# A change to a kernel

A Trainium2 kernel in raw Bass. Each change is traced through the code before it is run; then its result is given, and at the end why.

## The inputs

From the reference program:

~~~python
kernel_name = 'mk_prb_d2_jaxref_r8_e28b7a'
~~~

The reference program's inputs, by name, type and shape:

~~~text
L0_attn_tokens: float32 [4, 1024, 128]
L0_attn_wq: float32 [8, 128, 64]
L0_attn_wk: float32 [8, 128, 64]
L0_attn_wv: float32 [8, 128, 64]
L0_attn_wo: float32 [8, 64, 128]
L0_attn_w_lr: float32 [128, 2]
L0_attn_w_target: float32 [128, 128]
L0_attn_w_gates: float32 [128, 8]
L0_attn_rms_w: float32 [128]
L0_ffn_W_r: float32 [128, 128]
L0_ffn_W_k: float32 [128, 128]
L0_ffn_W_v: float32 [128, 128]
L0_ffn_mu_r: float32 [128]
L0_ffn_mu_k: float32 [128]
L1_attn_W_in: float32 [128, 384]
L1_attn_W_ctrl: float32 [128, 136]
L1_attn_b_ctrl: float32 [136]
L1_attn_w_q: float32 [128, 1, 4]
L1_attn_w_k: float32 [128, 1, 4]
L1_attn_w_v: float32 [128, 1, 4]
L1_attn_W_out: float32 [128, 128]
L1_attn_b_out: float32 [128]
L1_attn_ramp_logit: float32 [128]
L1_ffn_w1: float32 [512, 128]
L1_ffn_b1: float32 [512]
L1_ffn_w2: float32 [128, 512]
L1_ffn_b2: float32 [128]
~~~

## The kernel

This version passes the check below. Parts that the changes do not touch are left out, as marked.

~~~python
from contextlib import ExitStack
import concourse.bass as bass
from concourse import mybir
ALU = mybir.AluOpType
ACT = mybir.ActivationFunctionType
AX = mybir.AxisListType
F32 = mybir.dt.float32
BF16 = mybir.dt.bfloat16
ds = bass.ds
P = 128
EPS_LN = 1e-5
EPS_RMS = 1.1920928955078125e-07
MASKED = -1e30
Z_MIN = -44.0
def build(nc, A, out):
    B, N, D = A["L0_attn_tokens"].shape
    H, _, E = A["L0_attn_wq"].shape
    NT = N // P
    TILES = B * NT
    QUADS = TILES // 4
    PAIRS = H // 2
    STEPS = B * PAIRS
    UNITS = 2 * NT
# ... lines 24 to 34 left out
    with ExitStack() as ctx:
        def sb(name, shape, dt=F32):
            return ctx.enter_context(nc.sbuf_tensor(name, shape, dt))
# ... lines 38 to 68 left out
        def S(name):
            name = shared.get(name, (name,))[0]
            if name not in sems:
                sems[name] = ctx.enter_context(nc.semaphore(name))
            return sems[name]
        ps_all = ctx.enter_context(nc.psum_tensor("ps_all", [P, 8, 512], F32))
        def bank(i, n=1):
            return ps_all[:, i, :] if n == 1 else ps_all[:, i:i + n, :].rearrange("p b n -> p (b n)")
        X = sb("X", [P, TILES, D])
        stats = sb("stats", [P, TILES, 6])
        mean = sb("mean", [P, TILES])
        var = sb("var", [P, TILES])
        ve = sb("ve", [P, TILES])
# ... lines 82 to 88 stand in the diff
        w_in = sb("w_in", [P, 3 * D])
        w_ctrl = sb("w_ctrl", [P, CT])
        w_out = sb("w_out", [P, D])
        b_ctrl = sb("b_ctrl", [P, CT])
# ... lines 93 to 108 left out
        def sb(name, shape, dt=F32):
            return l0.enter_context(nc.sbuf_tensor(name, shape, dt))
        wv_sb = sb("wv_sb", [P, H, E])
        wg_sb = sb("wg_sb", [P, H])
        rms_w = sb("rms_w", [P, 1])
        wqk = sb("wqk", [P, 2, 2 * E])
        wo_sb = sb("wo_sb", [P, PAIRS, D])
        w3 = sb("w3", [P, 3, D])
        w3T = sb("w3T", [P, 3, D])
        mu = sb("mu", [P, 4])
        TT = sb("TT", [P, B * N])
        V = sb("V", [P, TILES, H * E])
        G = sb("G", [P, TILES, H])
        Pbuf = sb("Pbuf", [P, 4, N])
        PT = sb("PT", [P, 2, N])
        Qp = sb("Qp", [P, 2, N])
        K = sb("K", [P, N])
        Vp = sb("Vp", [P, NT, 2 * E])
        OT = sb("OT", [P, N])
        R = sb("R", [P, 2, 512])
        Sx = sb("Sx", [P, 4, 2, E])
        nb = sb("nb", [P, UNITS])
        rs = sb("rs", [P, UNITS])
        rinv = sb("rinv", [P, UNITS])
        gs = sb("gs", [P, 4, 2])
# ... lines 134 to 140 stand in the diff
        tmk = Pbuf[:, 3, 0:512]
# ... lines 142 to 151 stand in the diff
        l0.close()
        sb = persistent
        xn1 = sb("xn1", [P, B, D])
        x1T = sb("x1T", [P, 512])
# ... lines 156 to 214 left out
        def _(sp):
            for b in range(B):
                sp.dma_start(X[:, b * NT:(b + 1) * NT, :], x_dram[:, b * NT:(b + 1) * NT, :]).then_inc(S("x_loaded"), 16)
            for i, name in enumerate(("W_r", "W_k", "W_v")):
                sp.dma_start(w3[:, i, :], A["L0_ffn_" + name]).then_inc(S("w3_loaded"), 16)
            sp.dma_start(mu[:, 0:1], A["L0_ffn_mu_r"].rearrange("(d a) -> d a", a=1)).then_inc(S("mu_loaded"), 16)
            sp.dma_start(mu[:, 2:3], A["L0_ffn_mu_k"].rearrange("(d a) -> d a", a=1)).then_inc(S("mu_loaded"), 16)
            sp.dma_start(rms_w[:, :], A["L0_attn_rms_w"].rearrange("(d a) -> d a", a=1)).then_inc(S("rms_loaded"), 16)
            sp.dma_start(wv_sb[:, :, :], A["L0_attn_wv"].rearrange("h d e -> d h e")).then_inc(S("wv_loaded"), 16)
            sp.dma_start(wg_sb[:, :], A["L0_attn_w_gates"]).then_inc(S("wv_loaded"), 16)
# ... lines 225 to 238 left out
            def load_qk(p):
                sp.dma_start(wqk[:, 0, :].rearrange("d (h e) -> d h e", h=2),
                             A["L0_attn_wq"][ds(p * 2, 2)].rearrange("h d e -> d h e")).then_inc(S("wqk_loaded"), 16)
                sp.dma_start(wqk[:, 1, :].rearrange("d (h e) -> d h e", h=2),
                             A["L0_attn_wk"][ds(p * 2, 2)].rearrange("h d e -> d h e")).then_inc(S("wqk_loaded"), 16)
            load_qk(0)
            with sp.Fori(0, STEPS) as n:
                nxt = sp.snap(((n + 1) % PAIRS))
                sp.wait_ge(S("proj_done"), n + 1)
                load_qk(nxt)
            sp.wait_ge(S("wqk_loaded"), 32 * (STEPS + 1))
            with sp.Fori(0, NT) as s:
                sp.wait_ge(S("res_ready"), s + 1)
                sp.dma_start(out_dram.rearrange("p (g t) d -> p g t d", g=B)[:, :, ds(s, 1), :].rearrange("p g a d -> p g (a d)"),
                             res[:, :, :]).then_inc(S("stored"), 16)
# ... lines 254 to 260 stand in the diff
            g.memset(xT[:, 0, 0:1], 0.0).then_inc(S("halo_zero"), 1)
            g.wait_ge(S("ident_zero"), 2)
            g.affine_select(out=ident[:, :], in_=ident[:, :], compare_op=ALU.not_equal, fill=1.0,
                            base=0, pattern=[[-1, P]], channel_multiplier=1).then_inc(S("ident_set"), 1)
            g.affine_select(out=causal[:, :], in_=causal[:, :], compare_op=ALU.is_ge, fill=MASKED,
                            base=0, pattern=[[-1, P]], channel_multiplier=1).then_inc(S("causal_set"), 1)
            g.wait_ge(S("ident_set"), 1)
            g.tensor_copy(identb[:, :], ident[:, :]).then_inc(S("causal_set"), 1)
            g.wait_ge(S("mu_loaded"), 32)
# ... lines 270 to 298 stand in the diff
                g.tensor_tensor(w12s[:, 0, t * D:(t + 1) * D], w12s[:, 0, t * D:(t + 1) * D],
                                alpha[:, t:t + 1].to_broadcast([P, D]), ALU.mult)
            g.tensor_tensor(w12s[:, 1, :], w12s[:, 1, :], alpha[:, FT:FT + 1].to_broadcast([P, FT * P]),
                            ALU.mult).then_inc(S("bin_step"), 1)
            g.wait_ge(S("bin_step"), 1)
            g.tensor_tensor(w12s[:, :, :], w12s[:, :, :], w12[:, :, :], ALU.subtract).then_inc(S("bin_step"), 1)
            g.wait_ge(S("bin_step"), 2)
            g.tensor_tensor(w12[:, :, :], w12[:, :, :], w12s[:, :, :], ALU.add).then_inc(S("bin_ready"), 1)
            g.wait_ge(S("x1_done"), 1 + STEPS)
# ... lines 308 to 313 left out
            g.memset(Tx[:, :, :], 0.0)
            g.memset(Px[:, :, :], 0.0)
            g.memset(Ax[:, :, :, :], 0.0)
            g.memset(St[:, :, :, :], 0.0)
# ... lines 318 to 327 stand in the diff
                    ins.then_inc(S(done), 1)
            def over(ap, shape, at):
                return ap.unsqueeze(at).to_broadcast(shape)
            G3 = [P, GH, SUB]
            G4 = [P, B, H1, SUB]
            def front_gates(s, p):
# ... lines 334 to 337 left out
                tt(gam_b[:, :, :].rearrange("p (g h) j -> p g h j", g=B), over(bt, G4, 3),
                   below.unsqueeze(1).unsqueeze(1).to_broadcast(G4), ALU.mult, "bm_ready")
# ... lines 340 to 345 left out
                tt(laX[:, :, :].rearrange("p g (h e) -> p g h e", h=H1), over(la, G4, 3),
                   ones[:, :].unsqueeze(1).unsqueeze(1).to_broadcast(G4), ALU.mult, "laX_ready")
# ... lines 348 to 371 left out
            with g.Fori(0, NT // 2 - 1) as i:
                front(i * 2 + 1, 1)
                front(i * 2 + 2, 0)
            front(NT - 1, 1)
        @block.scalar
        def _(act):
            act.wait_ge(S("w3_turned"), 1)
            act.activation(w3T[:, :, :], bank(0)[:, 0:384].rearrange("p (i d) -> p i d", i=3), ACT.Copy).then_inc(S("w3T_ready"), 1)
            act.wait_ge(S("w12_loaded"), 32)
            act.wait_ge(S("l1_loaded"), 16 * 15)
# ... lines 382 to 406 stand in the diff
                act.activation(Qp[64:128, 1, :], bank(0, 2)[64:128, :], ACT.Copy, scale=SCALE).then_inc(S("qk_act"), 1)
            act.wait_ge(S("q_zero"), 1)
            qk_evac(1)
            with act.Fori(0, STEPS) as n:
                for k in range(UNITS + 2):
                    if k < UNITS:
                        W = (k // 2 + 1) * P
                        if k >= 4:
                            act.wait_ge(S("PT_turned"), n * UNITS + (k - 3))
                        act.wait_ge(S("max_ready"), n * UNITS + (k + 1))
                        act.activation(Pbuf[:, k % 4, 0:W], bank(2 * (k % 2), 2)[:, 0:W], ACT.Exp,
                                       bias=nb[:, k:k + 1], accum_out=rs[:, k:k + 1]).then_inc(S("exp_done"), 1)
                    if k >= 2 and (k - 2) // 2 >= 4:
                        u = k - 2
                        W = (u // 2 + 1) * P
                        act.wait_ge(S("PT_turned"), n * UNITS + (u + 1))
                        act.wait_ge(S("pv_done"), n * UNITS + (u - 1))
                        act.activation(PT[:, u % 2, 512:W], bank(5)[:, 0:W - 512], ACT.Copy).then_inc(S("PT_hi"), 1)
                    if k in (10, UNITS + 1):
                        half = int(k != 10)
# ... lines 427 to 432 stand in the diff
                if after:
                    act.wait_ge(S(after), count(after, s))
                ins = act.activation(out, src, func, **kw)
                if done:
                    ins.then_inc(S(done), 1)
            def spread(s, dst, src, done, after):
                act.wait_ge(S(after), count(after, s))
                for q in range(NB):
                    r = slice(q * SUB, (q + 1) * SUB)
                    ins = act.activation(dst[r, :, q * SUB:(q + 1) * SUB], src[r, :, :], ACT.Copy)
                ins.then_inc(S(done), 1)
            def f_x1T(s):
                cp(s, x1T[:, :], bank(0), "x1T_ready", "xn1_turned")
                act.activation(qkv_in[:, :, :, 0:3].rearrange("p i g k -> p (i g) k"),
                               qkv_in[:, :, :, P:P + 3].rearrange("p i g k -> p (i g) k"), ACT.Copy).then_inc(S("halo_ready"), 1)
            def f_qkv(s):
                act.wait_ge(S("halo_ready"), count("halo_ready", s))
                for i in range(3):
                    act.wait_ge(S(f"qkv{i}_done"), count(f"qkv{i}_done", s))
                    act.activation(cy[:, i, :, :], bank(1 + i).rearrange("p (g t) -> p g t", g=B), ACT.Copy,
                                   scale=conv_w[:, i, 3:4])
                    act.activation(qkv_in[:, i, :, 3:], bank(1 + i).rearrange("p (g t) -> p g t", g=B),
                                   ACT.Copy).then_inc(S(f"qkv{i}_ready"), 1)
            def f_sigmoid_e(s):
                cp(s, sg[:, :, :], ctl[:, :, :], "sg_e", "ctl_ready", ACT.Exp, scale=-1.0)
# ... lines 458 to 540 left out
            with act.Fori(0, NT // 2 - 1) as i:
                round_of(i * 2, 0, True)
                round_of(i * 2 + 1, 1, True)
            round_of(NT - 2, 0, True)
            round_of(NT - 1, 1, False)
        @block.tensor
        def _(pe):
            pe.wait_ge(S("ident_set"), 1)
            pe.wait_ge(S("w3_loaded"), 48)
            for i in range(3):
                ins = pe.transpose(bank(0)[:, i * P:(i + 1) * P], w3[:, i, :], ident[:, :])
# ... lines 552 to 590 stand in the diff
                    ins = pe.matmul(bank(2 * c_first + c), wqk[:, c_first, :],
                                    TT[:, ds(b_next * N + c * 512, 512)], start=True, stop=True)
                return ins
            pe.wait_ge(S("V_ready"), TILES)
            pe.wait_ge(S("TT_ready"), QUADS)
            pe.wait_ge(S("x_ffn"), QUADS)
# ... lines 597 to 599 left out
            for c in (0, 1):
                for j in range(2):
                    ins = pe.matmul(bank(2 * c + j), wqk[:, c, :], TT[:, j * 512:(j + 1) * 512], start=True, stop=True)
            ins.then_inc(S("proj_done"), 1)
            with pe.Fori(0, STEPS) as n:
                nxt = pe.snap((n + 1) % STEPS)
                pr = pe.snap(n % PAIRS)
                for k in range(UNITS + 3):
                    if k < UNITS:
                        ib, hh = divmod(k, 2)
                        if k == 0:
                            pe.wait_ge(S("qk_act"), n + 1)
                            pe.wait_ge(S("qk_dve"), n + 1)
                        if k >= 2:
                            pe.wait_ge(S("exp_done"), n * UNITS + (k - 1))
# ... lines 615 to 622 left out
                        ins.then_inc(S("scores_done"), 1)
                    if k == UNITS:
                        pe.wait_ge(S("wqk_loaded"), n * 32 + 64)
                        pe.wait_ge(S("exp_done"), n * UNITS + (UNITS - 1))
                        project(nxt, 0)
                    if 2 <= k < UNITS + 2:
                        u = k - 2
                        if u == 0:
                            pe.wait_ge(S("x1_done"), n + 1)
                        else:
                            pe.wait_ge(S("PT_lo"), n * UNITS + u)
                            if u - 1 >= 8:
                                pe.wait_ge(S("PT_hi"), n * 8 + (u - 8))
                        pe.wait_ge(S("exp_done"), n * UNITS + (u + 1))
# ... lines 637 to 639 left out
                        ins.then_inc(S("PT_turned"), 1)
                    if k == UNITS + 1:
                        project(nxt, 1).then_inc(S("proj_done"), 1)
                    if k in (10, UNITS + 1):
                        half = int(k != 10)
                        pe.wait_ge(S("Sx_ready"), n * 2 + (half + 1))
                        if half:
                            pe.wait_ge(S("OT_ready"), n * 2 + 1)
# ... lines 648 to 651 left out
                    if 3 <= k:
# ... lines 653 to 657 left out
                        if u == 8:
                            pe.wait_ge(S("R_ready"), n * 2 + 1)
                        pe.wait_ge(S("PT_lo"), n * UNITS + (u + 1))
# ... lines 661 to 666 left out
                        ins.then_inc(S("pv_done"), 1)
                for ib in range(NT):
                    if ib % 4 == 0:
                        pe.wait_ge(S("OT_ready"), n * 2 + (ib // 4 + 1))
                    ins = pe.matmul(bank(4 + ib // 4)[:, (ib % 4) * P:(ib % 4 + 1) * P], OT[:, ib * P:(ib + 1) * P],
                                    wo_sb[:, ds(pr, 1), :].rearrange("p a d -> p (a d)"), start=True, stop=True)
                ins.then_inc(S("wo_done"), 1)
            pe.wait_ge(S("x1_done"), 1 + STEPS)
            pe.wait_ge(S("bin_ready"), 1)
            pe.wait_ge(S("qk_act"), STEPS + 1)
            pe.wait_ge(S("qk_dve"), STEPS + 1)
# ... lines 678 to 816 left out
            def round_of(s, p, ahead):
# ... lines 818 to 852 left out
                if ahead:
# ... lines 854 to 869 left out
            with pe.Fori(0, NT // 2 - 1) as i:
                round_of(i * 2, 0, True)
                round_of(i * 2 + 1, 1, True)
            round_of(NT - 2, 0, True)
            round_of(NT - 1, 1, False)
        @block.vector
# ... lines 876 to 882 stand in the diff
                v.wait_ge(S(name), 2)
                v.tensor_scalar(mean[:, :], mean[:, :], 0.5, None, ALU.mult)
# ... lines 885 to 890 stand in the diff
            v.tensor_reduce(alpha[:, FT:FT + 1], w12[:, 1, :], AX.X, ALU.add, apply_absolute_value=True).then_inc(S("alpha_sum"), 1)
            v.wait_ge(S("alpha_sum"), 1)
            v.tensor_scalar(alpha[:, 0:FT], alpha[:, 0:FT], 1.0 / D, None, ALU.mult).then_inc(S("alpha_ready"), 1)
            v.tensor_scalar(alpha[:, FT:FT + 1], alpha[:, FT:FT + 1], 1.0 / (FT * P), None, ALU.mult).then_inc(S("alpha_ready"), 1)
            v.wait_ge(S("sign_ready"), 3)
# ... lines 896 to 949 stand in the diff
            v.wait_ge(S("V_ready"), TILES)
            v.tensor_scalar(Vp[:, :, :], V[:, 0:NT, 0:2 * E], 1.0, None, ALU.mult).then_inc(S("Vp_ready"), 1)
            v.wait_ge(S("proj_done"), 1)
# ... lines 953 to 1009 stand in the diff
            RS = rstd[:, :].rearrange("p (g t) -> p g t", g=B)
            def wait(s, *names):
                for name in names:
                    v.wait_ge(S(name), count(name, s))
            def over(ap, shape, at):
                return ap.unsqueeze(at).to_broadcast(shape)
# ... lines 1016 to 1020 left out
            def f_xn(s):
                for g in range(B):
                    ins = v.tensor_scalar(xn1[:, g, :], XS[:, g, ds(s, 1), :].rearrange("p a d -> p (a d)"),
                                          MS[:, g, ds(s, 1)], RS[:, g, ds(s, 1)], ALU.subtract, ALU.mult)
                ins.then_inc(S("xn1_ready"), 1)
            def f_control(s):
                wait(s, "ctrl_done")
                for i in range(2):
                    ins = v.tensor_tensor(ctl[:, 2 * i:2 * i + 2, :], bank(i)[:, 0:2 * CT].rearrange("p (g c) -> p g c", g=2),
                                          over(b_ctrl[:, :], [P, 2, CT], 1), ALU.add)
                ins.then_inc(S("ctl_raw"), 1)
                wait(s, "ctl_raw")
                v.tensor_scalar(ctl[:, :, :], ctl[:, :, :], Z_MIN, None, ALU.max).then_inc(S("ctl_ready"), 1)
            def f_alpha(s):
                wait(s, "sg_ready")
                v.tensor_scalar(al[:, :, :], sg[:, :, 0:H1], 0.98, 0.01, ALU.mult, ALU.add).then_inc(S("al_ready"), 1)
            def f_conv(s, k):
                for i in range(3):
                    wait(s, f"qkv{i}_ready" if k == 2 else f"conv{i}_{k + 1}")
                    v.scalar_tensor_tensor(cy[:, i, :, :], qkv_in[:, i, :, k:k + P], conv_w[:, i, k:k + 1],
                                           cy[:, i, :, :], ALU.mult, ALU.add).then_inc(S(f"conv{i}_{k}"), 1)
            def f_clamp(s):
                for i in range(3):
                    wait(s, f"conv{i}_0")
                    v.tensor_scalar(ce[:, i, :, :], cy[:, i, :, :], Z_MIN, None, ALU.max).then_inc(S(f"conv{i}_done"), 1)
# ... lines 1046 to 1050 left out
            def f_residual(s, p):
                wait(s, "ffn_out")
                v.tensor_tensor(acc[:, p, :, :].unsqueeze(2), XS[:, :, ds(s, 1), :], bank(2).rearrange("p (g a d) -> p g a d", g=B, a=1),
                                ALU.add).then_inc(S("acc_ready"), 1)
                wait(s, "acc_ready")
                v.tensor_tensor(acc[:, p, :, :], acc[:, p, :, :], over(b2row[:, :], [P, B, D], 1), ALU.add).then_inc(S("acc2_ready"), 1)
            def refine(y, x, t, names, s, last):
# ... lines 1058 to 1062 left out
                v.scalar_tensor_tensor(y, t, 1.5, y, ALU.add, ALU.mult).then_inc(S(last), 1)
            def f_sums(s):
# ... lines 1065 to 1069 left out
                v.tensor_reduce(ss[:, :, :], sq[:, :, :, :].rearrange("p i g (h e) -> p i (g h) e", e=E1), AX.X, ALU.add).then_inc(S("ss_raw"), 1)
# ... lines 1071 to 1097 left out
            def b_pairs(s, p):
# ... lines 1099 to 1101 left out
                v.tensor_tensor(Tc[:, :, :], over(eye, G3, 1), Tc[:, :, :], ALU.subtract).then_inc(S("T0_ready"), 1)
                wait(s, "T0_ready")
                v.transpose(flat(Zc[:, 0, :, :]), flat(Tc[:, :, :])).then_inc(S("Z0_ready"), 1)
            def b_join(s, k):
                wait(s, f"ZY{k}_done")
                v.tensor_tensor(Zc[:, (k + 1) % 2, :, :], Zc[:, k % 2, :, :], bank(5).rearrange("p (g j) -> p g j", g=GH),
                                ALU.subtract).then_inc(S(f"Z{k + 1}_ready"), 1)
# ... lines 1109 to 1115 left out
            def b_pw(s, p):
                wait(s, "PW_done", "Qd_ready")
                pw = bank(4, 2).rearrange("p (g j) -> p g j", g=GH)
                v.tensor_tensor(Mo[:, :, :], Qd[:, p, :, :], pw[:, :, SUB:], ALU.subtract).then_inc(S("Mo_ready"), 1)
# ... lines 1120 to 1134 left out
            def b_state(s):
                wait(s, "St0_ready", "Bc_ready")
                for q in range(NB):
                    wait(s, f"AS{q}_done")
                    v.tensor_tensor(St[:, q + 1, :, :], bank(4)[:, 0:P].rearrange("p (g j) -> p g j", g=B),
                                    Bc[:, q, :, :], ALU.add).then_inc(S(f"St{q + 1}_ready"), 1)
# ... lines 1141 to 1145 left out
            def b_read_sums(s):
# ... lines 1147 to 1149 left out
                v.tensor_reduce(rss[:, :], rsq, AX.X, ALU.add).then_inc(S("rss_raw"), 1)
                wait(s, "rss_raw")
                v.tensor_scalar(rss[:, :], rss[:, :], 1.0 / E1, 1e-6, ALU.mult, ALU.add).then_inc(S("rss_ready"), 1)
# ... lines 1153 to 1157 left out
            def b_out(s, p):
                wait(s, "out_done")
                v.tensor_tensor(ao[:, :, :], bank(7).rearrange("p (g d) -> p g d", g=B), over(b_out_row, [P, B, D], 1),
                                ALU.add).then_inc(S("out_read"), 1)
# ... lines 1162 to 1166 left out
                v.tensor_tensor(res[:, :, :], acc[:, p, :, :], ao[:, :, :], ALU.add).then_inc(S("res_ready"), 1)
# ... lines 1168 to 1261 left out
~~~

## The check

Each version is built for the chip and then run in the instruction-level simulator with its race detector on. The run must end, and the outputs must be finite and agree with the reference within bounds. A version can fail by a data race, a semaphore race, a deadlock, NaN or inf, wrong values, a read of memory that it has not written, or a refusal by the build. The simulator fills memory that was never written with NaN and refuses most reads of bytes that still belong to an earlier tile. The race detector takes semaphore waits and drains, with what follows from them, as order. Queue order serves between TensorE's matmuls and transposes, except in the row-tile case below; on another engine it does not order a compute instruction's write after an earlier compute instruction's read, whatever the distance. It also counts as data races, when nothing orders them, two engines on one PSUM bank and 32-partition quadrant, reads included; two matmuls from different row tiles of one tiling mode into one bank and quadrant; and two Pool instructions in which different Q7 cores both read or both write the same 16 partitions, the cores being counted from each operand's start partition. A wait on an engine's compute instruction covers its earlier compute instructions. Most reads of SBUF or PSUM bytes last written under another tensor's name are refused, padding included.

## Change 1, to the kernel above

~~~diff
--- before.py
+++ after.py
@@ -82,7 +82,6 @@
         rstd = sb("rstd", [P, TILES])
         rms2 = sb("rms2", [P, TILES])
         rrms = sb("rrms", [P, TILES])
-        neg_half = sb("neg_half", [P, TILES])
         ident = sb("ident", [P, P])
         identb = sb("identb", [P, P], BF16)
         causal = sb("causal", [P, P], BF16)
@@ -134,7 +133,7 @@
         xn = Pbuf[:, 0, 0:512].rearrange("p (t d) -> p t d", t=4)
         tn = Pbuf[:, 0, 512:1024].rearrange("p (t d) -> p t d", t=4)
         xT = sb("xT", [P, 2, 1 + 512])
-        tS = Pbuf[:, 1, 0:512]
+        tS = sb("tS", [P, 2, 512])
         xr = Pbuf[:, 1, 512:1024]
         xk = Pbuf[:, 2, 0:512]
         tmr = Pbuf[:, 2, 512:1024]
@@ -142,10 +141,8 @@
         kr = Pbuf[:, 3, 512:1024]
         ka = PT[:, 0, 0:512]
         er = PT[:, 0, 512:1024]
-        rr = PT[:, 1, 0:512]
         fo = PT[:, 1, 512:1024]
-        eg = sb("eg", [P, 32])
-        rg = sb("rg", [P, 32])
+        eg = sb("eg", [P, 2, 32])
         w12 = sb("w12", [P, 2, 512])
         w12s = sb("w12s", [P, 2, 512])
         alpha = sb("alpha", [P, FT + 1])
@@ -254,7 +251,6 @@
             sp.wait_ge(S("stored"), 16 * (NT + 1))
         @block.gpsimd
         def _(g):
-            g.memset(neg_half[:, :], -0.5).then_inc(S("half_set"), 1)
             g.memset(ident[:, :], 0.0).then_inc(S("ident_zero"), 1)
             g.memset(causal[:, :], 0.0).then_inc(S("ident_zero"), 1)
             g.memset(Qp[:, :, :], 0.0).then_inc(S("q_zero"), 1)
@@ -270,29 +266,23 @@
             for c in (0, 2):
                 g.tensor_scalar(mu[:, c + 1:c + 2], mu[:, c:c + 1], -1.0, 1.0, ALU.mult, ALU.add).then_inc(S("mu_set"), 1)
             g.wait_ge(S("mu_set"), 2)
-            g.wait_ge(S("half_set"), 1)
-            g.wait_ge(S("stats_done"), 1)
-            g.tensor_scalar(ve[:, :], var[:, :], EPS_LN, None, ALU.add).then_inc(S("rstd_step"), 1)
-            g.wait_ge(S("rstd_step"), 1)
-            g.tensor_tensor(rstd[:, :], ve[:, :], neg_half[:, :], ALU.pow).then_inc(S("rstd_step"), 1)
-            g.wait_ge(S("rstd_step"), 2)
-            g.tensor_tensor(rms2[:, :], rstd[:, :], rstd[:, :], ALU.mult).then_inc(S("rstd_step"), 1)
-            g.wait_ge(S("rstd_step"), 3)
-            g.tensor_tensor(ve[:, :], rms2[:, :], var[:, :], ALU.mult).then_inc(S("rstd_step"), 1)
-            g.wait_ge(S("rstd_step"), 4)
-            g.tensor_scalar(rms2[:, :], ve[:, :], EPS_RMS, None, ALU.add).then_inc(S("rstd_step"), 1)
-            g.wait_ge(S("rstd_step"), 5)
-            g.tensor_tensor(rrms[:, :], rms2[:, :], neg_half[:, :], ALU.pow).then_inc(S("rstd_step"), 1)
-            with g.Fori(0, B) as b:
-                for qd in range(2):
-                    w = b * 2 + (qd + 1)
-                    g.wait_ge(S("xT_ready"), w)
-                    g.tensor_tensor(tmr, xT[:, qd, 0:512], mu[:, 1:2].to_broadcast([P, 512]), ALU.mult)
-                    g.tensor_tensor(tmk, xT[:, qd, 0:512], mu[:, 3:4].to_broadcast([P, 512]), ALU.mult).then_inc(S("shift_ready"), 1)
-                    g.wait_ge(S("tS_ready"), w)
-                    g.tensor_copy(TT[:, ds(b * N + qd * 512, 512)], tS).then_inc(S("TT_ready"), 1)
-                    g.wait_ge(S("kr_ready"), w)
-                    g.tensor_tensor(ka, kr, kr, ALU.mult).then_inc(S("ka_ready"), 1)
+            def shift(i, qd):
+                g.wait_ge(S("xT_ready"), i + 1)
+                g.tensor_tensor(tmr, xT[:, qd, 0:512], mu[:, 1:2].to_broadcast([P, 512]), ALU.mult)
+                g.tensor_tensor(tmk, xT[:, qd, 0:512], mu[:, 3:4].to_broadcast([P, 512]), ALU.mult).then_inc(S("shift_ready"), 1)
+                g.wait_ge(S("tS_ready"), i + 1)
+                g.tensor_copy(TT[:, ds(i * 512, 512)], tS[:, qd, :]).then_inc(S("TT_ready"), 1)
+            def group(i, qd, ahead=True):
+                g.wait_ge(S("kr_ready"), i + 1)
+                g.tensor_tensor(ka, kr, kr, ALU.mult).then_inc(S("ka_ready"), 1)
+                if ahead:
+                    shift(i + 1, 1 - qd)
+            shift(0, 0)
+            with g.Fori(0, B - 1) as b:
+                group(b * 2, 0)
+                group(b * 2 + 1, 1)
+            group(QUADS - 2, 0)
+            group(QUADS - 1, 1, False)
             g.wait_ge(S("sign_ready"), 3)
             g.wait_ge(S("alpha_ready"), 2)
             for t in range(FT):
@@ -318,10 +308,6 @@
             g.memset(res[:, :, :], 0.0).then_inc(S("stored"), 16)
             g.memset(gam_t[:, :, :], 0.0).then_inc(S("l1_zero"), 1)
             g.wait_ge(S("l1_zero"), 1)
-            g.wait_ge(S("stats_done"), 2)
-            g.tensor_scalar(ve[:, :], var[:, :], EPS_LN, None, ALU.add).then_inc(S("rstd_step"), 1)
-            g.wait_ge(S("rstd_step"), 7)
-            g.tensor_tensor(rstd[:, :], ve[:, :], neg_half[:, :], ALU.pow).then_inc(S("rstd_step"), 1)
             def tt(out, a, b, op, done=None):
                 ins = g.tensor_tensor(out, a, b, op)
                 if done:
@@ -382,25 +368,49 @@
             act.activation(w12s[:, 0, :], w12[:, 0, :], ACT.Sign).then_inc(S("sign_ready"), 1)
             act.activation(w12s[:, 1, :], w12[:, 1, :], ACT.Sign).then_inc(S("sign_ready"), 1)
             act.activation(ramp[:, :], ramp[:, :], ACT.Exp, scale=-1.0).then_inc(S("sign_ready"), 1)
+            def first_root(y, x, t, nth):
+                act.wait_ge(S("root_in"), nth)
+                act.activation(t, x, ACT.Ln).then_inc(S("root_log"), 1)
+                act.wait_ge(S("root_log"), nth)
+                act.activation(y, t, ACT.Exp, scale=-0.5).then_inc(S("root_exp"), 1)
+            first_root(rstd[:, :], ve[:, :], rms2[:, :], 1)
+            first_root(rrms[:, :], ve[:, :], rms2[:, :], 2)
             act.wait_ge(S("halo_zero"), 1)
-            with act.Fori(0, B) as b:
-                for qd in range(2):
-                    w = b * 2 + (qd + 1)
-                    act.wait_ge(S("xn_turned"), w)
-                    if qd == 1:
-                        act.wait_ge(S("xT_ready"), w - 1)
-                        act.activation(xT[:, 1, 0:1], xT[:, 0, 512:513], ACT.Copy)
-                    act.activation(xT[:, qd, 1:513], bank(0), ACT.Copy).then_inc(S("xT_ready"), 1)
-                    act.wait_ge(S("z_ready"), (b * 2 + qd) * 2 + 1)
-                    act.activation(eg[:, :], eg[:, :], ACT.Exp, scale=-1.0).then_inc(S("eg_ready"), 1)
-                    act.wait_ge(S("k_done"), w)
-                    act.activation(kr, bank(2), ACT.Relu).then_inc(S("kr_ready"), 1)
-                    act.wait_ge(S("z_ready"), (b * 2 + qd) * 2 + 2)
-                    act.activation(er, er, ACT.Exp, scale=-1.0).then_inc(S("er_ready"), 1)
-                    for t in range(4):
-                        act.wait_ge(S("v_done"), (b * 2 + qd) * 4 + (t + 1))
-                        act.activation(V[:, ds((b * 2 + qd) * 4 + t, 1), :].rearrange("p a n -> p (a n)"),
-                                       bank(6 + t % 2), ACT.Copy).then_inc(S("V_ready"), 1)
+            def turned_x(i, qd):
+                act.wait_ge(S("xn_turned"), i + 1)
+                if qd == 1:
+                    act.wait_ge(S("xT_ready"), i)
+                    act.activation(xT[:, 1, 0:1], xT[:, 0, 512:513], ACT.Copy)
+                act.activation(xT[:, qd, 1:513], bank(0), ACT.Copy).then_inc(S("xT_ready"), 1)
+            def group(i, qd, ahead=True):
+                def values(t):
+                    act.wait_ge(S("v_done"), i * 4 + (t + 1))
+                    act.activation(V[:, ds(i * 4 + t, 1), :].rearrange("p a n -> p (a n)"),
+                                   bank(6 + t % 2), ACT.Copy).then_inc(S("V_ready"), 1)
+                act.wait_ge(S("k_done"), i + 1)
+                act.activation(kr, bank(2), ACT.Relu).then_inc(S("kr_ready"), 1)
+                act.wait_ge(S("z_ready"), i * 2 + 1)
+                act.activation(eg[:, qd, :], eg[:, qd, :], ACT.Exp, scale=-1.0).then_inc(S("z_exp"), 1)
+                act.wait_ge(S("z_ready"), i * 2 + 2)
+                act.activation(er, er, ACT.Exp, scale=-1.0).then_inc(S("z_exp"), 1)
+                if ahead:
+                    turned_x(i + 1, 1 - qd)
+                values(0)
+                values(1)
+                act.wait_ge(S("z_exp"), i * 2 + 2)
+                act.activation(eg[:, qd, :], eg[:, qd, :], ACT.Ln, bias=1.0).then_inc(S("z_log"), 1)
+                act.activation(er, er, ACT.Ln, bias=1.0).then_inc(S("z_log"), 1)
+                values(2)
+                values(3)
+                act.wait_ge(S("z_log"), i * 2 + 2)
+                act.activation(er, er, ACT.Exp, scale=-1.0).then_inc(S("z_sigmoid"), 1)
+                act.activation(eg[:, qd, :], eg[:, qd, :], ACT.Exp, scale=-1.0).then_inc(S("z_sigmoid"), 1)
+            turned_x(0, 0)
+            with act.Fori(0, B - 1) as b:
+                group(b * 2, 0)
+                group(b * 2 + 1, 1)
+            group(QUADS - 2, 0)
+            group(QUADS - 1, 1, False)
             def qk_evac(nth):
                 act.wait_ge(S("proj_done"), nth)
                 act.activation(Qp[0:64, 0, :], bank(0, 2)[0:64, :], ACT.Copy, scale=SCALE)
@@ -427,6 +437,7 @@
                         act.wait_ge(S("R_turned"), n * 2 + (half + 1))
                         act.activation(R[:, half, :], bank(7 - half), ACT.Copy).then_inc(S("R_ready"), 1)
                 qk_evac(n + 2)
+            first_root(rstd[:, :], ve[:, :], rms2[:, :], 3)
             act.wait_ge(S("x1_done"), 1 + STEPS)
             act.wait_ge(S("l1_zero"), 1)
             def cp(s, out, src, done, after=None, func=ACT.Copy, **kw):
@@ -552,39 +563,53 @@
             ins.then_inc(S("w3_turned"), 1)
             pe.wait_ge(S("wv_loaded"), 32)
             pe.wait_ge(S("w3T_ready"), 1)
-            with pe.Fori(0, B) as b:
-                for qd in range(2):
-                    w = b * 2 + (qd + 1)
-                    pe.wait_ge(S("xn_ready"), w)
-                    for t in range(4):
-                        ins = pe.transpose(bank(0)[:, t * P:(t + 1) * P], xn[:, t, :], ident[:, :])
-                    ins.then_inc(S("xn_turned"), 1)
-                    pe.wait_ge(S("tn_ready"), w)
-                    for t in range(4):
-                        ins = pe.transpose(bank(1)[:, t * P:(t + 1) * P], tn[:, t, :], ident[:, :])
-                    ins.then_inc(S("tn_turned"), 1)
-                    pe.wait_ge(S("tS_ready"), w)
-                    for t in range(4):
-                        ins = pe.matmul(bank(5)[:, t * H:(t + 1) * H], tS[:, t * P:(t + 1) * P], wg_sb[:, :],
-                                        start=True, stop=True)
-                    ins.then_inc(S("gates_done"), 1)
-                    pe.wait_ge(S("xrk_ready"), w)
-                    pe.matmul(bank(2), w3T[:, 1, :], xk, start=True, stop=True).then_inc(S("k_done"), 1)
-                    for t in range(4):
-                        ins = pe.matmul(bank(3)[:, t * P:(t + 1) * P], xr[:, t * P:(t + 1) * P], w3T[:, 0, :],
-                                        start=True, stop=True)
-                    ins.then_inc(S("r_done"), 1)
-                    for t in range(4):
-                        pe.wait_ge(S("V_credit"), 1)
-                        if t >= 2:
-                            pe.wait_ge(S("V_ready"), (b * 2 + qd) * 4 + (t - 1))
-                        pe.matmul(bank(6 + t % 2), tS[:, t * P:(t + 1) * P],
-                                  wv_sb[:, :, :].rearrange("p h e -> p (h e)"), start=True, stop=True).then_inc(S("v_done"), 1)
-                    pe.wait_ge(S("ka_ready"), w)
-                    for t in range(4):
-                        ins = pe.matmul(bank(4)[:, t * P:(t + 1) * P], ka[:, t * P:(t + 1) * P], w3T[:, 2, :],
-                                        start=True, stop=True)
-                    ins.then_inc(S("v2_done"), 1)
+            def turn(i):
+                if not isinstance(i, int) or i:
+                    pe.wait_ge(S("xT_ready"), i)
+                    pe.wait_ge(S("tS_ready"), i)
+                pe.wait_ge(S("xn_ready"), i + 1)
+                for t in range(4):
+                    ins = pe.transpose(bank(0)[:, t * P:(t + 1) * P], xn[:, t, :], ident[:, :])
+                ins.then_inc(S("xn_turned"), 1)
+                pe.wait_ge(S("tn_ready"), i + 1)
+                for t in range(4):
+                    ins = pe.transpose(bank(1)[:, t * P:(t + 1) * P], tn[:, t, :], ident[:, :])
+                ins.then_inc(S("tn_turned"), 1)
+            def gates(i, qd):
+                pe.wait_ge(S("tS_ready"), i + 1)
+                for t in range(4):
+                    ins = pe.matmul(bank(5)[:, t * H:(t + 1) * H], tS[:, qd, t * P:(t + 1) * P], wg_sb[:, :],
+                                    start=True, stop=True)
+                ins.then_inc(S("gates_done"), 1)
+            def group(i, qd, ahead=True):
+                pe.wait_ge(S("xrk_ready"), i + 1)
+                pe.matmul(bank(2), w3T[:, 1, :], xk, start=True, stop=True).then_inc(S("k_done"), 1)
+                for t in range(4):
+                    ins = pe.matmul(bank(3)[:, t * P:(t + 1) * P], xr[:, t * P:(t + 1) * P], w3T[:, 0, :],
+                                    start=True, stop=True)
+                ins.then_inc(S("r_done"), 1)
+                if ahead:
+                    turn(i + 1)
+                for t in range(4):
+                    pe.wait_ge(S("V_credit"), 1)
+                    if t >= 2:
+                        pe.wait_ge(S("V_ready"), i * 4 + (t - 1))
+                    pe.matmul(bank(6 + t % 2), tS[:, qd, t * P:(t + 1) * P],
+                              wv_sb[:, :, :].rearrange("p h e -> p (h e)"), start=True, stop=True).then_inc(S("v_done"), 1)
+                pe.wait_ge(S("ka_ready"), i + 1)
+                for t in range(4):
+                    ins = pe.matmul(bank(4)[:, t * P:(t + 1) * P], ka[:, t * P:(t + 1) * P], w3T[:, 2, :],
+                                    start=True, stop=True)
+                ins.then_inc(S("v2_done"), 1)
+                if ahead:
+                    gates(i + 1, 1 - qd)
+            turn(0)
+            gates(0, 0)
+            with pe.Fori(0, B - 1) as b:
+                group(b * 2, 0)
+                group(b * 2 + 1, 1)
+            group(QUADS - 2, 0)
+            group(QUADS - 1, 1, False)
             def project(i, c_first):
                 b_next = i // PAIRS
                 for c in range(2):
@@ -876,7 +901,7 @@
         def _(v):
             def row_moments(name, raw="stats_raw"):
                 even, odd = stats[:, :, 1], stats[:, :, 4]
-                v.wait_ge(S(raw), QUADS)
+                v.wait_ge(S(raw), B)
                 v.tensor_tensor(mean[:, :], even, odd, ALU.add).then_inc(S(name), 1)
                 v.tensor_tensor(ve[:, :], even, odd, ALU.subtract).then_inc(S(name), 1)
                 v.tensor_tensor(rms2[:, :], stats[:, :, 2], stats[:, :, 5], ALU.add).then_inc(S(name), 1)
@@ -885,6 +910,80 @@
                 v.scalar_tensor_tensor(ve[:, :], ve[:, :], 0.25, ve[:, :], ALU.mult, ALU.mult).then_inc(S(name), 1)
                 v.wait_ge(S(name), 4)
                 v.scalar_tensor_tensor(var[:, :], rms2[:, :], 1.0 / D, ve[:, :], ALU.mult, ALU.add).then_inc(S("stats_done"), 1)
+            def tile_stats(q, name):
+                for t in range(NT):
+                    ins = v.bn_stats(stats[:, ds(q * NT + t, 1), :].rearrange("p a s -> p (a s)"),
+                                     X[:, ds(q * NT + t, 1), :].rearrange("p a d -> p (a d)"))
+                ins.then_inc(S(name), 1)
+            def refine_root(y, x, t, nth):
+                v.wait_ge(S("root_exp"), nth)
+                v.tensor_tensor(t, y, y, ALU.mult).then_inc(S("root_step"), 1)
+                v.wait_ge(S("root_step"), nth * 3 - 2)
+                v.scalar_tensor_tensor(t, t, -0.5, x, ALU.mult, ALU.mult).then_inc(S("root_step"), 1)
+                v.wait_ge(S("root_step"), nth * 3 - 1)
+                v.scalar_tensor_tensor(y, t, 1.5, y, ALU.add, ALU.mult).then_inc(S("root_step"), 1)
+                v.wait_ge(S("root_step"), nth * 3)
+            v.wait_ge(S("x_loaded"), 16 * B)
+            with v.Fori(0, B) as q:
+                tile_stats(q, "stats_raw")
+            row_moments("row_step")
+            v.wait_ge(S("stats_done"), 1)
+            v.tensor_scalar(ve[:, :], var[:, :], EPS_LN, None, ALU.add).then_inc(S("root_in"), 1)
+            refine_root(rstd[:, :], ve[:, :], rms2[:, :], 1)
+            v.tensor_tensor(rms2[:, :], rstd[:, :], rstd[:, :], ALU.mult).then_inc(S("rms_step"), 1)
+            v.wait_ge(S("rms_step"), 1)
+            v.tensor_tensor(ve[:, :], rms2[:, :], var[:, :], ALU.mult).then_inc(S("rms_step"), 1)
+            v.wait_ge(S("rms_step"), 2)
+            v.tensor_scalar(ve[:, :], ve[:, :], EPS_RMS, None, ALU.add).then_inc(S("root_in"), 1)
+            refine_root(rrms[:, :], ve[:, :], rms2[:, :], 2)
+            v.memset(nb[:, 0:1], 0.0).then_inc(S("V_credit"), 1)
+            v.wait_ge(S("rms_loaded"), 16)
+            v.wait_ge(S("mu_loaded"), 32)
+            def normalise(i):
+                for t in range(4):
+                    ins = v.tensor_scalar(xn[:, t, :], X[:, ds(i * 4 + t, 1), :].rearrange("p a d -> p (a d)"),
+                                          mean[:, ds(i * 4 + t, 1)], rstd[:, ds(i * 4 + t, 1)],
+                                          ALU.subtract, ALU.mult)
+                ins.then_inc(S("xn_ready"), 1)
+                v.wait_ge(S("xn_ready"), i + 1)
+                for t in range(4):
+                    ins = v.tensor_scalar(tn[:, t, :], xn[:, t, :], rrms[:, ds(i * 4 + t, 1)], None, ALU.mult)
+                ins.then_inc(S("tn_ready"), 1)
+            def turned_t(i, qd):
+                v.wait_ge(S("tn_turned"), i + 1)
+                v.tensor_scalar(tS[:, qd, :], bank(1), rms_w[:, 0:1], None, ALU.mult).then_inc(S("tS_ready"), 1)
+            def mixed(i, qd):
+                v.wait_ge(S("shift_ready"), i + 1)
+                v.scalar_tensor_tensor(xr, xT[:, qd, 1:513], mu[:, 0:1], tmr, ALU.mult, ALU.add)
+                v.scalar_tensor_tensor(xk, xT[:, qd, 1:513], mu[:, 2:3], tmk, ALU.mult, ALU.add).then_inc(S("xrk_ready"), 1)
+            def group(i, qd, ahead=True):
+                if ahead:
+                    normalise(i + 1)
+                v.wait_ge(S("gates_done"), i + 1)
+                v.tensor_scalar(eg[:, qd, :], bank(5)[:, 0:32], Z_MIN, None, ALU.max).then_inc(S("z_ready"), 1)
+                v.wait_ge(S("r_done"), i + 1)
+                v.tensor_scalar(er, bank(3), Z_MIN, None, ALU.max).then_inc(S("z_ready"), 1)
+                if ahead:
+                    turned_t(i + 1, 1 - qd)
+                v.wait_ge(S("z_sigmoid"), i * 2 + 1)
+                v.wait_ge(S("v2_done"), i + 1)
+                v.tensor_tensor(fo, bank(4), er, ALU.mult).then_inc(S("fo_ready"), 1)
+                if ahead:
+                    mixed(i + 1, 1 - qd)
+                v.wait_ge(S("fo_ready"), i + 1)
+                v.tensor_tensor(X[:, ds(i * 4, 4), :], X[:, ds(i * 4, 4), :], fo.rearrange("p (t d) -> p t d", t=4),
+                                ALU.add).then_inc(S("x_ffn"), 1)
+                v.wait_ge(S("z_sigmoid"), i * 2 + 2)
+                v.tensor_scalar(G[:, ds(i * 4, 4), :], eg[:, qd, :].rearrange("p (t h) -> p t h", t=4), 1.0, None,
+                                ALU.mult).then_inc(S("G_ready"), 1)
+            normalise(0)
+            turned_t(0, 0)
+            mixed(0, 0)
+            with v.Fori(0, B - 1) as b:
+                group(b * 2, 0)
+                group(b * 2 + 1, 1)
+            group(QUADS - 2, 0)
+            group(QUADS - 1, 1, False)
             v.wait_ge(S("w12_loaded"), 32)
             v.tensor_reduce(alpha[:, 0:FT], w12[:, 0, :].rearrange("p (t d) -> p t d", t=FT), AX.X, ALU.add,
                             apply_absolute_value=True)
@@ -896,54 +995,6 @@
             v.tensor_scalar(ramp[:, :], ramp[:, :], 1.0, None, ALU.add).then_inc(S("ramp_step"), 1)
             v.wait_ge(S("ramp_step"), 1)
             v.reciprocal(ramp[:, :], ramp[:, :]).then_inc(S("ramp_ready"), 1)
-            v.wait_ge(S("x_loaded"), 16 * B)
-            with v.Fori(0, QUADS) as q:
-                for t in range(4):
-                    ins = v.bn_stats(stats[:, ds(q * 4 + t, 1), :].rearrange("p a s -> p (a s)"),
-                                     X[:, ds(q * 4 + t, 1), :].rearrange("p a d -> p (a d)"))
-                ins.then_inc(S("stats_raw"), 1)
-            row_moments("row_step")
-            v.memset(rg[:, 0:1], 0.0).then_inc(S("V_credit"), 1)
-            v.wait_ge(S("rms_loaded"), 16)
-            v.wait_ge(S("mu_loaded"), 32)
-            v.wait_ge(S("rstd_step"), 6)
-            with v.Fori(0, B) as b:
-                for qd in range(2):
-                    w = b * 2 + (qd + 1)
-                    q4 = b * 8 + qd * 4
-                    for t in range(4):
-                        ins = v.tensor_scalar(xn[:, t, :], X[:, ds(q4 + t, 1), :].rearrange("p a d -> p (a d)"),
-                                              mean[:, ds(q4 + t, 1)], rstd[:, ds(q4 + t, 1)],
-                                              ALU.subtract, ALU.mult)
-                    ins.then_inc(S("xn_ready"), 1)
-                    v.wait_ge(S("xn_ready"), w)
-                    for t in range(4):
-                        ins = v.tensor_scalar(tn[:, t, :], xn[:, t, :], rrms[:, ds(q4 + t, 1)], None, ALU.mult)
-                    ins.then_inc(S("tn_ready"), 1)
-                    v.wait_ge(S("tn_turned"), w)
-                    v.tensor_scalar(tS, bank(1), rms_w[:, 0:1], None, ALU.mult).then_inc(S("tS_ready"), 1)
-                    v.wait_ge(S("shift_ready"), w)
-                    v.scalar_tensor_tensor(xr, xT[:, qd, 1:513], mu[:, 0:1], tmr, ALU.mult, ALU.add)
-                    v.scalar_tensor_tensor(xk, xT[:, qd, 1:513], mu[:, 2:3], tmk, ALU.mult, ALU.add).then_inc(S("xrk_ready"), 1)
-                    v.wait_ge(S("gates_done"), w)
-                    v.tensor_scalar(eg[:, :], bank(5)[:, 0:32], Z_MIN, None, ALU.max).then_inc(S("z_ready"), 1)
-                    v.wait_ge(S("r_done"), w)
-                    v.tensor_scalar(er, bank(3), Z_MIN, None, ALU.max).then_inc(S("z_ready"), 1)
-                    v.wait_ge(S("eg_ready"), w)
-                    v.tensor_scalar(rg[:, :], eg[:, :], 1.0, None, ALU.add).then_inc(S("sig_step"), 1)
-                    v.wait_ge(S("er_ready"), w)
-                    v.tensor_scalar(rr, er, 1.0, None, ALU.add).then_inc(S("sig_step"), 1)
-                    v.wait_ge(S("sig_step"), w * 4 - 2)
-                    v.reciprocal(rg[:, :], rg[:, :]).then_inc(S("sig_step"), 1)
-                    v.reciprocal(rr, rr).then_inc(S("sig_step"), 1)
-                    v.wait_ge(S("sig_step"), w * 4)
-                    v.tensor_scalar(G[:, ds(q4, 4), :], rg[:, :].rearrange("p (t h) -> p t h", t=4), 1.0, None,
-                                    ALU.mult).then_inc(S("G_ready"), 1)
-                    v.wait_ge(S("v2_done"), w)
-                    v.tensor_tensor(fo, bank(4), rr, ALU.mult).then_inc(S("fo_ready"), 1)
-                    v.wait_ge(S("fo_ready"), w)
-                    v.tensor_tensor(X[:, ds(q4, 4), :], X[:, ds(q4, 4), :], fo.rearrange("p (t d) -> p t d", t=4),
-                                    ALU.add).then_inc(S("x_ffn"), 1)
             def copy_v(i, pr):
                 v.tensor_scalar(Vp[:, :, :], V[:, ds((i // PAIRS) * NT, NT), ds(pr * 2 * E, 2 * E)], 1.0, None,
                                 ALU.mult).then_inc(S("Vp_ready"), 1)
@@ -953,57 +1004,57 @@
             v.tensor_copy(K[:, :], bank(2, 2)).then_inc(S("qk_dve"), 1)
             v.wait_ge(S("x_ffn"), QUADS)
             v.memset(gs[:, 0, 0:1], 0.0).then_inc(S("x1_done"), 1)
-            with v.Fori(0, STEPS) as n:
-                nxt = v.snap((n + 1) % STEPS)
-                nxt_pair = v.snap((n + 1) % PAIRS)
-                pr = v.snap(n % PAIRS)
-                tile0 = v.snap((n // PAIRS) * NT)
-                for k in range(UNITS + 2):
-                    if k < UNITS:
-                        W = (k // 2 + 1) * P
-                        v.wait_ge(S("scores_done"), n * UNITS + (k + 1))
-                        v.tensor_reduce(nb[:, k:k + 1], bank(2 * (k % 2), 2)[:, 0:W], AX.X, ALU.max,
-                                        negate=True).then_inc(S("max_ready"), 1)
-                    if k >= 2:
-                        u = k - 2
-                        W = min(512, (u // 2 + 1) * P)
-                        if u >= 2:
-                            v.wait_ge(S("pv_done"), n * UNITS + (u - 1))
-                        v.wait_ge(S("PT_turned"), n * UNITS + (u + 1))
-                        v.tensor_copy(PT[:, u % 2, 0:W], bank(4)[:, 0:W]).then_inc(S("PT_lo"), 1)
-                    if k in (9, UNITS + 1):
-                        half = int(k != 9)
-                        v.wait_ge(S("exp_done"), n * UNITS + (8 * half + 8))
-                        v.reciprocal(rinv[:, 8 * half:8 * half + 8], rs[:, 8 * half:8 * half + 8]).then_inc(S("gs_step"), 1)
-                        v.wait_ge(S("gs_step"), n * 4 + (2 * half + 1))
-                        v.tensor_tensor(gs[:, :, :], rinv[:, 8 * half:8 * half + 8].rearrange("p (t h) -> p t h", h=2),
-                                        G[:, ds(tile0 + 4 * half, 4), ds(pr * 2, 2)], ALU.mult).then_inc(S("gs_step"), 1)
-                        v.wait_ge(S("gs_step"), n * 4 + (2 * half + 2))
-                        v.tensor_copy(Sx[:, :, :, :], gs[:, :, :].unsqueeze(3).to_broadcast([P, 4, 2, E])).then_inc(S("Sx_ready"), 1)
-                    if k == 12:
-                        v.wait_ge(S("pv_done"), n * UNITS + 8)
-                        v.wait_ge(S("R_ready"), n * 2 + 1)
-                        v.tensor_tensor(OT[:, 0:512], bank(6), R[:, 0, :], ALU.mult).then_inc(S("OT_ready"), 1)
-                v.wait_ge(S("proj_done"), n + 2)
-                v.tensor_copy(K[:, :], bank(2, 2)).then_inc(S("qk_dve"), 1)
-                v.wait_ge(S("pv_done"), n * UNITS + UNITS)
-                v.wait_ge(S("R_ready"), n * 2 + 2)
-                v.tensor_tensor(OT[:, 512:1024], bank(7), R[:, 1, :], ALU.mult).then_inc(S("OT_ready"), 1)
-                copy_v(nxt, nxt_pair)
-                v.wait_ge(S("wo_done"), n + 1)
-                v.tensor_tensor(X[:, ds(tile0, NT), :], X[:, ds(tile0, NT), :],
-                                bank(4, 2).rearrange("p (t d) -> p t d", t=NT), ALU.add).then_inc(S("x1_done"), 1)
+            with v.Fori(0, B) as batch:
+                tile0 = v.snap(batch * NT)
+                with v.Fori(0, PAIRS) as pr:
+                    n = v.snap(batch * PAIRS + pr)
+                    nxt = v.snap((n + 1) % STEPS)
+                    nxt_pair = v.snap((n + 1) % PAIRS)
+                    for k in range(UNITS + 2):
+                        if k < UNITS:
+                            W = (k // 2 + 1) * P
+                            v.wait_ge(S("scores_done"), n * UNITS + (k + 1))
+                            v.tensor_reduce(nb[:, k:k + 1], bank(2 * (k % 2), 2)[:, 0:W], AX.X, ALU.max,
+                                            negate=True).then_inc(S("max_ready"), 1)
+                        if k >= 2:
+                            u = k - 2
+                            W = min(512, (u // 2 + 1) * P)
+                            if u >= 2:
+                                v.wait_ge(S("pv_done"), n * UNITS + (u - 1))
+                            v.wait_ge(S("PT_turned"), n * UNITS + (u + 1))
+                            v.tensor_copy(PT[:, u % 2, 0:W], bank(4)[:, 0:W]).then_inc(S("PT_lo"), 1)
+                        if k in (9, UNITS + 1):
+                            half = int(k != 9)
+                            v.wait_ge(S("exp_done"), n * UNITS + (8 * half + 8))
+                            v.reciprocal(rinv[:, 8 * half:8 * half + 8], rs[:, 8 * half:8 * half + 8]).then_inc(S("gs_step"), 1)
+                            v.wait_ge(S("gs_step"), n * 4 + (2 * half + 1))
+                            v.tensor_tensor(gs[:, :, :], rinv[:, 8 * half:8 * half + 8].rearrange("p (t h) -> p t h", h=2),
+                                            G[:, ds(tile0 + 4 * half, 4), ds(pr * 2, 2)], ALU.mult).then_inc(S("gs_step"), 1)
+                            v.wait_ge(S("gs_step"), n * 4 + (2 * half + 2))
+                            v.tensor_copy(Sx[:, :, :, :], gs[:, :, :].unsqueeze(3).to_broadcast([P, 4, 2, E])).then_inc(S("Sx_ready"), 1)
+                        if k == 12:
+                            v.wait_ge(S("pv_done"), n * UNITS + 8)
+                            v.wait_ge(S("R_ready"), n * 2 + 1)
+                            v.tensor_tensor(OT[:, 0:512], bank(6), R[:, 0, :], ALU.mult).then_inc(S("OT_ready"), 1)
+                    v.wait_ge(S("proj_done"), n + 2)
+                    v.tensor_copy(K[:, :], bank(2, 2)).then_inc(S("qk_dve"), 1)
+                    v.wait_ge(S("pv_done"), n * UNITS + UNITS)
+                    v.wait_ge(S("R_ready"), n * 2 + 2)
+                    v.tensor_tensor(OT[:, 512:1024], bank(7), R[:, 1, :], ALU.mult).then_inc(S("OT_ready"), 1)
+                    copy_v(nxt, nxt_pair)
+                    v.wait_ge(S("wo_done"), n + 1)
+                    v.tensor_tensor(X[:, ds(tile0, NT), :], X[:, ds(tile0, NT), :],
+                                    bank(4, 2).rearrange("p (t d) -> p t d", t=NT), ALU.add).then_inc(S("x1_done"), 1)
+                v.wait_ge(S("x1_done"), batch * PAIRS + (PAIRS + 1))
+                tile_stats(batch, "stats_raw2")
             v.wait_ge(S("x1_done"), 1 + STEPS)
-            with v.Fori(0, QUADS) as q:
-                for t in range(4):
-                    ins = v.bn_stats(stats[:, ds(q * 4 + t, 1), :].rearrange("p a s -> p (a s)"),
-                                     X[:, ds(q * 4 + t, 1), :].rearrange("p a d -> p (a d)"))
-                ins.then_inc(S("stats_raw2"), 1)
             row_moments("row_step2", "stats_raw2")
+            v.wait_ge(S("stats_done"), 2)
+            v.tensor_scalar(ve[:, :], var[:, :], EPS_LN, None, ALU.add).then_inc(S("root_in"), 1)
+            refine_root(rstd[:, :], ve[:, :], rms2[:, :], 3)
             v.wait_ge(S("bin_done"), 1)
             v.tensor_copy(w1T[:, :], bank(0)).then_inc(S("bin_turned"), 1)
             v.tensor_copy(w2T[:, :, :].rearrange("p t d -> p (t d)"), bank(1)).then_inc(S("bin_turned"), 1)
-            v.wait_ge(S("rstd_step"), 8)
             v.wait_ge(S("l1_zero"), 1)
             XS = X[:, :, :].rearrange("p (g t) d -> p g t d", g=B)
             MS = mean[:, :].rearrange("p (g t) -> p g t", g=B)
~~~

### Trace

1. Hunks in order.
- Persistent: `neg_half` goes.
- l0: `tS` becomes its own `[P, 2, 512]` instead of part of `Pbuf`. `rr` and `rg` go, and `eg` becomes `[P, 2, 32]`.
- gpsimd: the pow chain is removed, the loop becomes `shift`/`group`, and the second pow chain goes.
- scalar: adds `first_root` (`root_in`, `root_log`, `root_exp`) and `turned_x`. Its `group` takes sigmoid by Exp, Ln, Exp (`z_exp`, `z_log`, `z_sigmoid`). A third root follows the steps.
- tensor: `turn`, `gates`, `group` on banks 0 to 7.
- vector: `raw` waits for B, and `tile_stats`, `refine_root` and a pipelined group are added. The alpha and ramp work moves after the groups, the pair loop becomes nested, and statistics are taken per batch.

2. Sizes. `bank(..)` viewed with g=B and 128 columns gives B=4. With `q4 = b * 8` and `xn1` per batch, NT=8, TILES=32, QUADS=8. Space grows by about 4 KiB for `tS`; the total cannot be formed from the printed lines. Semaphores: five names go (`half_set`, `rstd_step`, `eg_ready`, `er_ready`, `sig_step`) and eight come. The `shared` map is left out, so that total is open too.

3. Loop coverage. `Fori(0, B - 1)` runs b=0..2, giving groups 0..5 with lookahead to 6; then `group(6, 0)` reaches 7 and `group(7, 1, False)` stops. All engines have this shape. `tile_stats` covers 8 tiles for each of q=0..3 and increments 4 times, so `v.wait_ge(S(raw), B)` is met exactly.

4. First roots. Vector writes `ve` after `stats_done` 1, which covers the reads of `ve` and `rms2` in the `var` line. Scalar waits `root_in` 1, takes Ln into `rms2`, waits `root_log`, and writes Exp(-0.5·) into `rstd`. `refine_root` waits `root_exp` 1, then `root_step` 1, 2, 3; for nth=2 it is 4, 5, 6, and for nth=3 it is 7, 8, 9. The formula is y(1.5 − 0.5·x·y²), a correct Newton step. `rms_step` 1 and 2 separate the `ve` rewrites. Each write is preceded by a wait covering the earlier reader.

5. Can the pipeline stall? Start: vector `normalise(0)`, tensor `turn(0)` (no waits on earlier groups, as i is int 0), scalar `turned_x(0, 0)`, vector `turned_t(0)` giving `tS_ready` 1, Pool `shift(0, 0)`, vector `mixed(0)` giving `xrk_ready` 1, and `gates(0)`.
Group i: tensor issues k and r; vector has already written xn for i+1, then has `gates_done` i+1 and `r_done` i+1 and posts `z_ready`. `turn(i+1)` needs `xT_ready` i+1, posted in the previous scalar group. Scalar evacuates kr, takes two Exps, then `turned_x(i+1)` on `xn_turned` i+2. The V matmuls trade with `values`; Pool gives `ka_ready` i+1 after kr alone. `z_sigmoid` follows `values(3)`. `mixed(i+1)` needs `shift_ready` i+2, which needs only `xT_ready` i+2. `gates(i+1)` needs `tS_ready` i+2, posted before vector waits on `z_sigmoid`. No cycle. At i=7 all lookahead waits are absent.

6. PSUM reuse.
- Bank 0: `turn(i+1)` waits `xT_ready` i+1. Bank 1: it waits `tS_ready` i+1.
- Bank 2: k(i) follows the tensor wait on `ka_ready` i, which follows `kr_ready` i.
- Banks 3 and 4: r(i) and v2(i) follow `xrk_ready` i+1, which vector posts after reading both in group i-1.
- Bank 5: `gates(i+1)` waits `tS_ready` i+2, after the `eg` read.
- Banks 6 and 7: t=0 and t=1 have only `V_credit`. Could values(2) or values(3) of group i-1 still be reading? `turned_x(i)` now precedes them, so `xT_ready` no longer covers them. But `xrk_ready` i+1 comes from `mixed(i)`, after `v.wait_ge(S("z_sigmoid"), ...)` with value 2(i-1)+1, and that scalar Exp follows `values(3)`. For i=4: `xrk_ready` 5, `z_sigmoid` 7, V_ready 16. Ordered.

7. SBUF reuse in the groups.
- `xn`, `tn`: `normalise(i+1)` follows the vector wait on `tn_turned` i+1.
- `tS[:, 1-qd]`: `turned_t(i+1)` overwrites group i-1. `tn_turned` i+2 covers the V matmuls and gates of i-1. The Pool copy to `TT` of i-1 precedes shift(i), and vector waited `shift_ready` i+1 in `mixed(i)`.
- `xT`: `xn_turned` i+2 follows `xrk_ready` i+1, covering mixed and shift of i-1. The carried column 512 read by scalar is covered because `turn(i+1)` waited `xT_ready` i+1.
- `tmr`, `tmk`: shift(i+1) waits `xT_ready` i+2, which follows `xrk_ready` i+1, so mixed(i) has read them.
- `xr`, `xk`: `r_done` i+1 was waited.
- `kr`: `k_done` i+1 follows `ka_ready` i. `ka`: `kr_ready` i+1 follows k(i), issued after v2(i-1).

8. Vector's own writes after its reads, where queue order does not serve.
- `er`: er(i) waits `r_done` i+1, after `xrk_ready` i+1, posted after fo(i-1).
- `eg[:, qd]`: eg(i) waits `gates_done` i+1, after `tS_ready` i+1 from `turned_t(i)` in group i-1, which follows the `G` line of i-2.
- `fo`: fo(i) follows the own wait on `xn_ready` i+2, after the X add of i-1. For i=7 there is no normalise; `z_ready` of group 7 goes to scalar and returns as `z_sigmoid` 15, covering it.
- X: the add on tile group i writes what normalise(i) read, covered by `xn_ready` i+1.

9. Sigmoid values. Clamped z ≥ -44, so Exp(-z) ≤ about 1.3e19; Ln with `bias=1.0` computes ln(1+e), then Exp(-·) is the sigmoid. The Trainium skill gives scale and bias as immediates or pointers. In-place steps on scalar are separated by waits on `z_exp` and `z_log`. `er` is incremented first on `z_sigmoid`, matching vector's 2i+1.

10. `G` now comes after `x_ffn`, so does `x_ffn` 8 still cover G of group 7 before the pair loop reads it? No, but vector then waits `alpha_sum` 1, posted by its own later reduce, which covers it.

11. Moved alpha and ramp. Pool waits `alpha_ready` only after its groups. Scalar's `sign_ready` does not need vector. No new cycle.

12. Into the pair loop: `Pbuf` and `PT` are rewritten after tensor's waits on `x_ffn`, `TT_ready` and `V_ready`; every alias's last read precedes `x_ffn` 8. `nb[:, 0:1]` has a memset long ordered before the first reduce by `V_credit`.

13. Nested loop: n = batch·4 + pr with PAIRS=4 (H=8 from `eg` width 32 over four tiles). `x1_done` after batch 0 is 1+4=5, matching `batch * PAIRS + (PAIRS + 1)`; after batch 3 it is 17. `tile_stats` then reads finished X. `stats` was last read before the `row_step` waits. `stats_raw2` reaches 4.

14. Third root: scalar reaches it after the steps and waits `root_in` 3; vector posts it after `stats_done` 2. `mean` and `rstd` are last read by normalise(7), long covered. Vector ends with `root_step` 9 before using `RS`. The later wait on `rstd_step` 8 is removed along with its writers.

15. The l0 growth moves `w12` by 4 KiB relative to the tensors that reuse that space; the lines allocating them are left out and no conflict is shown.

16. Weighing: no printed line yields a race, stall or bad value. The riskiest new access is the V matmul at t=0 into bank 6 while `values(2)` of the previous group might read it. It is closed by `v.wait_ge(S("z_sigmoid"), i * 2 + 1)` standing before `mixed`. Remaining doubt lies in unseen allocations and semaphore names. The forecast is a pass.

Verdict before the run: it passes the check (chance of passing: 84 in 100).

### Result

The version passed the check.

## Why change 1 passed

A near version failed with a data race:

~~~text
RaceCondition: Single-core race (core 0)
WRITE(eg) without proper synchronization with prior op READ(eg) which is DVE instruction #172, but this WRITE is only synchronized with DVE instructions through #168.
Prior Instruction I-4441 : DVE TensorScalarPtr wait:S[z_sigmoid]>=14 out=[dt.float32@G_set+192:[[256, 128], [1, 32]]] in=[dt.float32@eg_set:[[32, 128], [1, 32]], 1] op0=AluOpType.mult reverse0=False op1=AluOpType.bypass reverse1=False apply_transpose=False is_tensor_scalar_addr=False is_scalar_tensor_tensor=False is_tensor_tensor_scan=False negate_second_output=False  update:S[G_ready]++1
[cut]
~~~

From that version to this one (the hunks that bear on the fault; 3 others are left out):

~~~diff
--- before.py
+++ after.py
@@ -143,5 +143,5 @@
         er = PT[:, 0, 512:1024]
         fo = PT[:, 1, 512:1024]
-        eg = sb("eg", [P, 32])
+        eg = sb("eg", [P, 2, 32])
         w12 = sb("w12", [P, 2, 512])
         w12s = sb("w12s", [P, 2, 512])
@@ -961,5 +961,5 @@
                     normalise(i + 1)
                 v.wait_ge(S("gates_done"), i + 1)
-                v.tensor_scalar(eg[:, :], bank(5)[:, 0:32], Z_MIN, None, ALU.max).then_inc(S("z_ready"), 1)
+                v.tensor_scalar(eg[:, qd, :], bank(5)[:, 0:32], Z_MIN, None, ALU.max).then_inc(S("z_ready"), 1)
                 v.wait_ge(S("r_done"), i + 1)
                 v.tensor_scalar(er, bank(3), Z_MIN, None, ALU.max).then_inc(S("z_ready"), 1)
@@ -975,5 +975,5 @@
                                 ALU.add).then_inc(S("x_ffn"), 1)
                 v.wait_ge(S("z_sigmoid"), i * 2 + 2)
-                v.tensor_scalar(G[:, ds(i * 4, 4), :], eg[:, :].rearrange("p (t h) -> p t h", t=4), 1.0, None,
+                v.tensor_scalar(G[:, ds(i * 4, 4), :], eg[:, qd, :].rearrange("p (t h) -> p t h", t=4), 1.0, None,
                                 ALU.mult).then_inc(S("G_ready"), 1)
             normalise(0)
~~~

The tightest place is `eg`. Vector writes it with the `Z_MIN` clamp and reads it in the last line of `group`, the `G` line.

The near version had one `eg`. Its message names the `G` read with `z_sigmoid>=14` and output offset 192, so i=6 (6·2+2; 24 tiles of 8 heads). The unprinted write is therefore likely the clamp of `group(QUADS - 1, 1, False)`. Before that clamp stands `gates_done` 8, which rests on `tS_ready` 8, posted before the `G` line of group 6. Vector's `fo_ready` 7 wait reaches further, likely to #168, with two `mixed` instructions, the X add and `G` (#172) after it. Earlier groups run `normalise(i + 1)` first, and its `xn_ready` wait covers the previous `G` line; the last group has none.

Now group 7 writes `eg[:, 1, :]`, last read by the `G` line of group 5. The `xn_ready` 8 wait inside `normalise(7)`, run in group 6, comes after that read and covers it.

The deciding rule is the check's: off TensorE, queue order does not order a write after an earlier read. The message confirms it. In the kernel before the change `G` read `rg`, and the `sig_step` wait covered the `eg` read. Whether the near version would harm a chip was not run.

The trace in hindsight. Step 8 decided it: eg(i) waits `gates_done` i+1, "which follows the `G` line of i-2", the last reader of the same half. Recounted for i=7: `turned_t(7)` runs in group 6, after the `G` line of group 5, as stated. Step 16 ranked the bank 6 matmul as riskiest, and its closing line holds; the near version shows that `eg` was the closer call. Step 8 noticed for `fo` that group 7 has no `normalise`, the same gap that broke the single `eg`. Steps 2 and 15 left the space total, the semaphore total and the reuse of l0 space open because the lines are left out; the pass settles these for build and simulator.

To carry over. When a loop is software-pipelined and its last trip drops the lookahead, check each buffer's write after its own engine's earlier read on that last trip: a wait inside the dropped part may have been the only order, and a second half may be needed.
